# A change to a kernel

A Trainium2 kernel in raw Bass. Each change is traced through the code before it is run; then its result is given, and at the end why.

## The inputs

The reference program's inputs, by name, type and shape:

~~~text
L0_attn_x: float32 [1, 1024, 256]
L0_attn_W_c: float32 [256, 64]
L0_attn_W_cp: float32 [256, 192]
L0_attn_W_qc: float32 [192, 2048]
L0_attn_W_qr: float32 [192, 1024]
L0_attn_W_kc: float32 [64, 2048]
L0_attn_W_kr: float32 [256, 64]
L0_attn_W_v: float32 [64, 2048]
L0_attn_W_o: float32 [2048, 256]
L0_attn_W_idx: float32 [256, 1024]
L0_attn_W_gate: float32 [256, 8]
L0_attn_W_sq: float32 [128, 128]
L0_attn_W_sk: float32 [128, 128]
L0_attn_W_sv: float32 [128, 128]
L0_attn_W_iout: float32 [128, 256]
L0_ffn_gate_w: float32 [8, 256]
L0_ffn_expert_w: float32 [8, 256, 256]
L0_ffn_expert_b: float32 [8, 256]
~~~

## The kernel

This version passes the check below. Parts that the changes do not touch are left out, as marked.

~~~python
import numpy as np
import concourse.bass as bass
from concourse import mybir
from contextlib import ExitStack
F32 = mybir.dt.float32
F32R = mybir.dt.float32r
BF16 = mybir.dt.bfloat16
U32 = mybir.dt.uint32
ALU = mybir.AluOpType
ACT = mybir.ActivationFunctionType
AX = mybir.AxisListType
P = 128
T, D = 1024, 256
NT, KD = T // P, D // P
E, O = 8, 256
CHUNKS = E // 2
NH, DK, DR, DV = 16, 128, 64, 128
KV, QL = 64, 192
QK = QL // 2
PAIRS = NH // 2
IH, ID, TOPK = 8, 128, 8
SEL = IH * TOPK
GT = 4
SCALE = 1.0 / float(np.sqrt(DK + DR))
# ... lines 25 to 27 left out
BANK = 512
class Ring:
    def __init__(self, banks, full, free, order):
        self.banks, self.full, self.free = banks, full, free
        self.at = {key: i for i, key in enumerate(order)}
        self.n = len(order)
    def use(self, key):
        i = self.at[key]
        b = i % len(self.banks)
# ... lines 37 to 60 stand in the diff
    return v // 2 + 1
def chunks_of(v):
    return (tiles_of(v) + GT - 1) // GT
def loop_items():
    items = []
# ... lines 66 to 74 stand in the diff
    return items
LOOP_ITEMS = loop_items()
assert len(LOOP_ITEMS) % 2 == 0
def turn_items(g, pair_count=PAIRS):
    first, last = isinstance(g, int) and g == 0, isinstance(g, int) and g == pair_count - 1
    base = len(T_ORDER)
    before = [len([i for i in range(base) if i % 2 == b]) for b in range(2)]
    missing = [len([1 for n, it in enumerate(LOOP_ITEMS) if it[3] and (base + n) % 2 == b]) for b in range(2)]
# ... lines 83 to 90 stand in the diff
        out[u].append((kind, args, b, start + count[b]))
        count[b] += 1
    return out
def turn_tail():
    last = turn_items(PAIRS - 1)
    seen = [0, 0]
    for items in last.values():
        for _, _, b, prior in items:
# ... lines 99 to 102 left out
    for i, key in enumerate(order):
# ... lines 104 to 106 left out
def build(nc, a, out):
    ctx = ExitStack()
    with ctx:
        def sb(name, shape, dt=F32):
            return ctx.enter_context(nc.sbuf_tensor(name, shape, dt))
        def sb_over(name, shape, base, dt=F32R):
            return nc.alloc_sbuf_tensor_at(name, shape, dt, offset=base)
        def base():
            return (nc.sbuf_base + 31) // 32 * 32
        def sem(name):
            return ctx.enter_context(nc.semaphore(name))
        x = sb("x", [P, NT, D])
        whi = sb("whi", [P, CHUNKS, KD, 2 * O], F32R)
# ... lines 120 to 126 stand in the diff
        sd = sb("sd", [P, NT])
        rs0 = sb("rs0", [P, NT])
        rstd = sb("rstd", [P, NT])
        logits = sb("logits", [P, NT, E])
# ... lines 131 to 138 left out
        iota8 = sb("iota8", [P, NT, E])
        wq_room = sb("wq_room", [P, 2 * NH * P])
        wq = wq_room[0:QK, :].rearrange("p (k h n) -> p k h n", k=2, h=NH)
        wraw = wq_room[:, :].rearrange("p (c k n) -> p c k n", c=CHUNKS, k=KD)
# ... lines 143 to 158 stand in the diff
        probs = sb("probs", [P, 4, T])
        xn = probs[:, 0:2, :].rearrange("p a (t n) -> p (a t) n", n=D)
        xnT = probs[:, 2:4, :]
        xhi = sb_over("xhi", [P, KD, T], probs_base + 2 * T * 4)
# ... lines 163 to 167 left out
        ctxT = sb("ctxT", [P, PAIRS, T])
# ... lines 169 to 174 left out
        ident = sb("ident", [P, P])
# ... lines 176 to 178 left out
        iorow = sb("iorow", [1, O])
        early1 = pT1[:, :, :, :].rearrange("p h k n -> p (h k n)")
        wlo = [sb_over(f"wlo{f}", [P, CHUNKS, KD, 2 * O], at) for f, at in enumerate((ctxT_base, pT0_base))]
        wo = early1[:, 0:4096].rearrange("p (h n) -> p h n", h=NH)
        wvT = early1[:, 4096:5120].rearrange("p (h n) -> p h n", h=NH)
        wkcT = early1[:, 5120:6144].rearrange("p (h n) -> p h n", h=NH)
# ... lines 185 to 191 stand in the diff
        hotT = early2[0:SEL, 3072:4096]
        onehot = early2[:, 4096:4608].rearrange("p (t s) -> p t s", t=NT)
        gT = early2[0:IH, 4608:5632]
        rowsT = early2[:, 5632:5760].rearrange("p (k s) -> p k s", k=KD)
        selT = early2[:, 5760:5824]
        sqkT = early2[:, 5824:5952].rearrange("p (w s) -> p w s", w=2)
        sv = early2[0:SEL, 5952:6080]
        blockmask = early2[0:SEL, 6080:6144]
        groups = early2[0:SEL, 6144:6152]
        ssc = early2[0:SEL, 6152:6216]
        sp_ = early2[0:SEL, 6216:6280]
        smean = early2[0:SEL, 6280:6288]
        soutT = early2[:, 6288:6296]
        ioT = early2[:, 6296:6304]
# ... lines 206 to 209 left out
        snm = early2[0:SEL, 6329:6330]
        ssum = early2[0:SEL, 6330:6331]
        srs = early2[0:SEL, 6331:6332]
        sprob = early2[0:SEL, 6336:6400]
        S = [ctx.enter_context(nc.psum_tensor(f"S{i}", [P, 2 * BANK], F32)) for i in range(2)]
        TB = [ctx.enter_context(nc.psum_tensor(f"TB{i}", [P, BANK], F32)) for i in range(2)]
        M = ctx.enter_context(nc.psum_tensor("M", [P, BANK], F32))
        C = ctx.enter_context(nc.psum_tensor("C", [P, BANK], F32))
        YB = [S[i // 2][:, (i % 2) * BANK:(i % 2 + 1) * BANK] for i in range(4)]
# ... lines 219 to 223 left out
        gate_in, latent_in, absorb_in, rope_in = sem("gate_in"), sem("latent_in"), sem("absorb_in"), sem("rope_in")
        wo_in, index_in = sem("wo_in"), sem("index_in")
        ident_made, masks_made, iotas_made = sem("ident_made"), sem("masks_made"), sem("iotas_made")
        pool_step = sem("pool_step")
        dve_step = sem("dve_step")
        var_ready, sd_ready, xn_ready = sem("var_ready"), sem("sd_ready"), sem("xn_ready")
        gap_ready, egap_ready, wts_ready = sem("gap_ready"), sem("egap_ready"), sem("wts_ready")
        y_full, y_free = [sem(f"y_full{i}") for i in range(4)], [sem(f"y_free{i}") for i in range(4)]
        t_full, t_free = [sem(f"t_full{i}") for i in range(2)], [sem(f"t_free{i}") for i in range(2)]
        m_full, m_free, c_full, c_free = sem("m_full"), sem("m_free"), sem("c_full"), sem("c_free")
# ... lines 234 to 241 stand in the diff
        yr = Ring(YB, y_full, y_free, Y_ORDER)
        tr = Ring([TB[0], TB[1]], t_full, t_free, T_ORDER)
        mr = Ring([M], [m_full], [m_free], M_ORDER)
        cr = Ring([C], [c_full], [c_free], C_ORDER)
# ... lines 246 to 252 left out
        def t_use(key):
            if key in tr.at:
                return tr.use(key)
            b, prior = tail[key]
            return TB[b], t_full[b], t_free[b], prior
# ... lines 258 to 270 stand in the diff
            qt, h = v // 2, v % 2
            n = min(GT, tiles_of(v) - GT * c)
# ... lines 273 to 278 stand in the diff
            x_v = a["x"].rearrange("(t p) n -> p t n", p=P)
            for i in range(4):
                sp.dma_start(x[:, 2 * i:2 * i + 2, :], x_v[:, 2 * i:2 * i + 2, :]).then_inc(x_in[i], 16)
            sp.dma_start(wgate[:, :, :], a["gate_w"]).then_inc(gate_in, 16)
            sp.dma_start(bexp[:, :], a["expert_b"]).then_inc(gate_in, 16)
            for c in range(CHUNKS):
                sp.dma_start(wraw[:, c, :, :], a["expert_w"][:, c, :, :]).then_inc(wexp_in[c], 16)
            sp.dma_start(wqcT, a["W_qc"]).then_inc(absorb_in, 16)
            sp.dma_start(wkcT, a["W_kc"]).then_inc(absorb_in, 16)
            sp.dma_start(wvT, a["W_v"]).then_inc(wo_in, 16)
            sp.dma_start(wo, a["W_o"]).then_inc(wo_in, 16)
            sp.wait_ge(wlo_ready, CHUNKS)
            sp.dma_start(wq[:, :, :, KV:P], a["W_qr"]).then_inc(latent_in, 16)
# ... lines 292 to 299 stand in the diff
            sp.dma_start(widx_gate[:, :, :], a["W_gate"]).then_inc(index_in, 16)
            for n, name in enumerate(("W_sq", "W_sk", "W_sv", "W_iout")):
# ... lines 302 to 308 stand in the diff
            for i in range(4):
                use = c_use(("bias", 1, i))
                sp.wait_ge(use[2], use[3] + 1)
                sp.dma_start(out_v[:, 2 * i:2 * i + 2, :], x[:, 2 * i:2 * i + 2, :]).then_inc(out_done, 16)
            sp.wait_ge(out_done, 16 * 4)
        @block.gpsimd
        def _(pool):
            steps = [0]
            def settle(ins):
                ins.then_inc(pool_step, 1)
                steps[0] += 1
                pool.wait_ge(pool_step, steps[0])
# ... lines 321 to 325 left out
            def low_activations(f, i):
                pool.wait_ge(xhi_ready, 4 * f + i + 1)
                cols = slice(256 * i, 256 * i + 256)
# ... lines 329 to 358 left out
            pool.affine_select(out=bm, in_=bm, compare_op=ALU.is_ge, fill=MASKED, base=TOPK - 1,
                               pattern=[[TOPK, IH], [0, TOPK]], channel_multiplier=-1).then_inc(masks_made, 1)
            settle(pool.memset(groups, 1.0 / TOPK))
            settle(pool.affine_select(out=groups, in_=groups, compare_op=ALU.is_ge, fill=0.0, base=0,
                                      pattern=[[-TOPK, IH]], channel_multiplier=1))
            pool.affine_select(out=groups, in_=groups, compare_op=ALU.is_ge, fill=0.0, base=TOPK - 1,
                               pattern=[[TOPK, IH]], channel_multiplier=-1).then_inc(masks_made, 1)
# ... lines 366 to 407 stand in the diff
                for u in range(UNITS):
                    if u == 1 and not first:
# ... lines 410 to 417 stand in the diff
            body(PAIRS - 1)
            spread(2 * PAIRS - 1, 1)
            pool.wait_ge(c_full, c_group(PAIRS - 1, 0) + 1)
# ... lines 421 to 425 left out
        def _(act):
            def root(n, half):
                act.wait_ge(var_ready, 2 * n + half + 1)
                act.activation(sd[:, 4 * half:4 * half + 4], varE[:, 4 * half:4 * half + 4], ACT.Sqrt) \
                    .then_inc(sd_ready, 1)
            def drain(use, dst, src_of, scale=None):
                bank, full, free, prior = use
                act.wait_ge(full, prior + 1)
                if scale is None:
                    act.copy(dst, src_of(bank)).then_inc(free, 1)
                else:
                    act.activation(dst, src_of(bank), ACT.Copy, scale=scale).then_inc(free, 1)
# ... lines 438 to 440 left out
            def split_drain(f, n, i):
                bank, full, free, prior = t_use(("xnT", n, i))
                view = bank[:, :].rearrange("p (k n) -> p k n", k=KD)
# ... lines 444 to 471 left out
            for i in range(4):
                k, half = i // 2, i % 2
                drain(yr.use(("absorb_k", i)), wq[:, k, 8 * half:8 * half + 8, 0:KV],
                      lambda b: b[0:QK, :].rearrange("p (h n) -> p h n", h=8))
# ... lines 476 to 507 stand in the diff
                    qt, h = u // 2, u % 2
                    for kind, args, b, prior in items[u]:
                        if kind == "probsT" and args[1] == 1:
                            probsT_drain(drain, (TB[b], t_full[b], t_free[b], prior), *args)
                    act.wait_ge(negmax_ready, UNITS * g + u + 1)
# ... lines 513 to 525 stand in the diff
                body(g)
            body(PAIRS - 1)
            for v in (UNITS - 2, UNITS - 1):
                probsT_drain(drain, t_use(("probsT", v, 1)), v, 1)
            drain(t_use(("sumsT", 1)), rT[:, 1, :], lambda bank: bank[:, :])
# ... lines 531 to 533 left out
        def _(pe):
            def begin(use):
                bank, full, free, prior = use
                if not isinstance(prior, int) or prior > 0:
                    pe.wait_ge(free, prior)
                return bank
# ... lines 540 to 628 left out
            for i in range(4):
                use = yr.use(("absorb_v", i))
                bank = begin(use)
                for n in range(2):
                    for h in range(2):
                        head = 4 * i + 2 * n + h
                        mm = pe.matmul(bank[64 * h:64 * h + 64, n * O:(n + 1) * O], wvT[:, head, :], wo[:, head, :],
                                       start=True, stop=True)
# ... lines 637 to 643 stand in the diff
                bank = begin(use)
# ... lines 645 to 675 stand in the diff
            def sel_onehot():
                use, bank = index_step("onehot")
                pe.wait_ge(hot_ready, 1)
                for t in range(NT):
                    mm = pe.transpose(bank[:, t * SEL:(t + 1) * SEL], hotT[:, t * P:(t + 1) * P], ident[0:SEL, 0:SEL])
                mm.then_inc(use[1], 1)
            def sel_rows():
                use, bank = index_step("rows")
                for k in range(KD):
                    for t in range(NT):
                        mm = pe.matmul(bank[:, k * SEL:(k + 1) * SEL], xn[:, t, k * P:(k + 1) * P], onehot[:, t, :],
                                       start=(t == 0), stop=(t == NT - 1))
                mm.then_inc(use[1], 1)
            def sel_states():
# ... lines 690 to 695 left out
            def sel_qkv():
# ... lines 697 to 700 left out
            def sel_scores():
                use, bank = index_step("sscores")
                pe.matmul(bank[0:SEL, 0:SEL], sqkT[:, 0, :], sqkT[:, 1, :], start=True, stop=True).then_inc(use[1], 1)
            def sel_mean():
# ... lines 705 to 708 left out
            def sel_out():
                use, bank = index_step("sout")
                pe.matmul(bank[:, 0:IH], sv, smean, start=True, stop=True).then_inc(use[1], 1)
            def sel_io():
                use, bank = index_step("io")
                pe.matmul(bank[:, 0:IH], ws3[:, 3, :], soutT, start=True, stop=True).then_inc(use[1], 1)
            def sel_row():
                use, bank = index_step("io_row")
                pe.wait_ge(wosum_ready, 1)
                for h in range(IH):
                    mm = pe.matmul(bank[0:1, 0:O], ioT[:, h:h + 1], wosum[:, h, :], start=(h == 0), stop=(h == IH - 1))
                mm.then_inc(use[1], 1)
# ... lines 721 to 751 stand in the diff
                s = S[u % 2]
                for c in range(0, w, BANK):
                    n = min(BANK, w - c)
# ... lines 755 to 762 left out
            def probs_turn(use, v, c):
                bank = begin(use)
                n = min(GT, tiles_of(v) - GT * c)
                for k in range(n):
                    kt = GT * c + k
                    mm = pe.transpose(bank[:, k * P:(k + 1) * P], probs[:, v % 4, kt * P:(kt + 1) * P], ident[:, :])
                mm.then_inc(use[1], 1)
            def sums_turn(use, n):
                bank = begin(use)
                pe.wait_ge(rwide_ready, n + 1)
# ... lines 773 to 775 left out
            def pv(group, kt, prior):
                if kt == 0:
                    pe.wait_ge(c_free, prior)
# ... lines 779 to 800 stand in the diff
                first, last = isinstance(g, int) and g == 0, isinstance(g, int) and g == PAIRS - 1
                items = turn_items(g)
                for u in range(UNITS):
                    if not first or u >= 2:
                        pe.wait_ge(probs_ready, UNITS * g + u - 1)
# ... lines 806 to 811 stand in the diff
                    if u >= PV_AT[0]:
                        pv(0, u - PV_AT[0], c_group(g, 0))
                    if not first and u < PV0_LATE:
# ... lines 815 to 822 stand in the diff
            body(0)
            with pe.Fori(1, PAIRS - 1) as g:
# ... lines 825 to 855 left out
        def _(dve):
            steps = [0]
            def settle(ins):
                ins.then_inc(dve_step, 1)
                steps[0] += 1
                dve.wait_ge(dve_step, steps[0])
            def tick(ins):
                ins.then_inc(dve_step, 1)
                steps[0] += 1
# ... lines 865 to 920 left out
            def combine(f, t):
                for c in range(CHUNKS):
                    bank, full, free, prior = y_use(("y", f, t, c))
                    dve.wait_ge(full, prior + 1)
                    for e in range(2):
                        ins = dve.scalar_tensor_tensor(out=x[:, t, :], in0=bank[:, e * O:(e + 1) * O],
# ... lines 927 to 933 left out
            def add_bias(f, i):
                bank, full, free, prior = c_use(("bias", f, i))
                dve.wait_ge(full, prior + 1)
                ins = dve.tensor_tensor(x[:, 2 * i:2 * i + 2, :], bank[:, :].rearrange("p (t n) -> p t n", t=2),
# ... lines 938 to 956 left out
            combine(0, 7)
            add_bias(0, 3)
# ... lines 959 to 964 stand in the diff
                dve.tensor_copy(dst, src(bank)).then_inc(free, 1)
            for i in range(2):
                use = yr.use(("index_gate", i))
                dve.wait_ge(use[2], use[3] + 1)
# ... lines 969 to 1002 stand in the diff
                dve.tensor_copy(dst, src_of(bank)).then_inc(free, 1)
            def group_sums(group, n):
                dve.wait_ge(probs_ready, n)
                dve.reciprocal(rsum[:, group, :, :], sums[:, group, :, :]).then_inc(rsum_ready, 1)
# ... lines 1007 to 1015 left out
            def body(g):
                first = isinstance(g, int) and g == 0
                items = turn_items(g)
                for u in range(UNITS):
                    qt = u // 2
                    for kind, args, b, prior in items[u]:
                        if kind == "probsT" and args[1] == 0:
                            probsT_drain(drain, (TB[b], t_full[b], t_free[b], prior), *args)
                    dve.wait_ge(scores_ready, UNITS * g + u + 1)
                    if u >= MASK_ON_DVE:
                        diagonal = S[u % 2][:, P * qt:P * (qt + 1)]
                        dve.tensor_tensor(diagonal, diagonal, causal[:, :], ALU.add).then_inc(masked, 1)
# ... lines 1028 to 1033 stand in the diff
                    if u == 1 and not first:
                        group_sums(1, UNITS * g)
                    if u == 9:
# ... lines 1037 to 1051 left out
            def residual(t):
                bank, full, free, prior = y_use(("project", t))
                dve.wait_ge(full, prior + 1)
                ins = dve.tensor_tensor(x[:, t, :], bank[:, 0:O], x[:, t, :], ALU.add)
# ... lines 1056 to 1080 left out
def kernel(L0_attn_x, L0_attn_W_c, L0_attn_W_cp, L0_attn_W_qc, L0_attn_W_qr, L0_attn_W_kc, L0_attn_W_kr, L0_attn_W_v,
# ... lines 1082 to 1088 left out
    cos, sin = np.cos(freqs).astype(np.float32), np.sin(freqs).astype(np.float32)
    def np_(v):
        return np.asarray(v)
    def tiles(v, p):
        v = np_(v)
        return v.reshape(v.shape[0] // p, p, -1).transpose(1, 0, 2)
    data = {
# ... lines 1096 to 1101 left out
        "W_v": np_(L0_attn_W_v).reshape(KV, NH, DV).transpose(2, 1, 0),
        "W_o": np_(L0_attn_W_o).reshape(NH, DV, D).transpose(1, 0, 2),
        "W_qr": np_(L0_attn_W_qr).reshape(2, QK, NH, DR)[..., halves].transpose(1, 0, 2, 3),
# ... lines 1105 to 1112 stand in the diff
        "W_sk": np_(L0_attn_W_sk),
        "W_sv": np_(L0_attn_W_sv),
        "W_iout": np_(L0_attn_W_iout)[:, 0:DV],
# ... lines 1116 to 1126 left out
~~~

## The check

Each version is built for the chip and then run in the instruction-level simulator with its race detector on. The run must end, and the outputs must be finite and agree with the reference within bounds. A version can fail by a data race, a semaphore race, a deadlock, NaN or inf, wrong values, a read of memory that it has not written, or a refusal by the build. The simulator fills memory that was never written with NaN and refuses most reads of bytes that still belong to an earlier tile.

## Change 1, to the kernel above

~~~diff
--- before.py
+++ after.py
@@ -37,24 +37,23 @@
         return self.banks[b], self.full[b], self.free[b], i // len(self.banks)
 UNITS = 2 * NT
 LAG = 2
-Q_LAG = 5
-Q_LATE = (UNITS - Q_LAG) // 2 + 1
-Q_SLOTS = 4
-SEXP_AT = 5
+Q_OWN = {0: 0, 2: 1}
+Q_NEXT = {9: 0, 11: 1}
+SPLIT_AT = 5
+INDEX_AT = {"selected": 0, "sqkv": 1, "sscores": 2, "smean": 4, "sout": 5, "io": 6, "io_row": 7, "io_all": 8}
 R_AT = {1: 6, 0: 14}
 PV_AT = {1: 4, 0: UNITS - 2}
 PV0_LATE = GT - (UNITS - PV_AT[0])
 Y_ORDER = [("y", 0, t, c) for t in range(NT) for c in range(CHUNKS)] \
     + [("absorb_k", i) for i in range(4)] + [("absorb_v", i) for i in range(4)] \
-    + [(name, *i) for half in range(2)
-       for name, i in (("index_gate", (half,)), ("latent_kv", (half,)), ("latent_q", (0, half)), ("latent_q", (1, half)))]
+    + [("index_gate", half) for half in range(2)] + [("latent_kv", half) for half in range(2)] \
+    + [("latent_q", m, half) for half in range(2) for m in range(2)]
 Y_TAIL = [("project", t) for t in range(NT)] \
     + [("y", 1, t, c) for t in range(NT) for c in range(CHUNKS)]
 def ffn_turns(f, n):
     return [("xnT", n, 0), ("xnT", n, 1), ("wT", f, 0), ("xnT", n, 2), ("xnT", n, 3), ("wT", f, 1)]
-T_ORDER = ffn_turns(0, 0) + [("xnT", 1, i) for i in range(4)] + [("keysT", i) for i in range(2)] \
-    + [("queryT", j) for j in range(Q_LATE)]
-M_ORDER = [("gate", 0, 0), ("gate", 0, 1)] + [("query", j) for j in range(NT)]
+T_ORDER = ffn_turns(0, 0) + [("xnT", 1, i) for i in range(4)] + [("values",)]
+M_ORDER = [("gate", 0, 0), ("gate", 0, 1)] + [("query", h) for h in range(2)]
 C_ORDER = [("bias", 0, i) for i in range(4)] \
     + [(s,) for s in ("onehot", "rows", "selected", "sqkv", "sscores", "smean", "sout", "io", "io_row", "io_all")]
 def tiles_of(v):
@@ -66,9 +65,6 @@
     for u in range(UNITS):
         v = (u - LAG) % UNITS
         items += [(u, "probsT", (v, c), u < LAG) for c in range(chunks_of(v))]
-        if u % 2 == 1:
-            j = (u - Q_LAG) // 2 % NT
-            items.append((u, "queryT", (j,), False))
         for group, at in R_AT.items():
             if at == u:
                 items.append((u, "sumsT", (group,), group == 1))
@@ -83,8 +79,6 @@
     count, out = [0, 0], {u: [] for u in range(UNITS)}
     for n, (u, kind, args, needs_earlier) in enumerate(LOOP_ITEMS):
         if first and needs_earlier:
-            continue
-        if last and kind == "queryT" and args[0] < Q_LATE:
             continue
         b = (base + n) % 2
         start = before[b] if first else before[b] - missing[b] + g * (len(LOOP_ITEMS) // 2)
@@ -120,7 +114,9 @@
         wgate = sb("wgate", [P, KD, E])
         bexp = sb("bexp", [E, O])
         wts = sb("wts", [P, NT, E])
-        wT = sb("wT", [E, T])
+        rows = sb("rows", [P, T])
+        wT = rows[0:E, :]
+        cosT = rows[KV:P, :]
         stats = sb("stats", [P, NT, 6])
         mv = sb("mv", [P, NT, 2])
         varE = sb("varE", [P, NT])
@@ -143,16 +139,19 @@
         wcp = sb("wcp", [P, KD, QL])
         wkv = sb("wkv", [P, KD, P])
         widx_gate = sb("widx_gate", [P, KD, IH])
+        cpT_base = base()
         cpT_room = sb("cpT_room", [P, 2, T])
-        cpT = cpT_room[0:QK, :, :]
         xraw = cpT_room[:, :, :]
-        kf = sb("kf", [P, NT, P])
+        cp_hi = sb_over("cp_hi", [QK, 2, T], cpT_base)
+        cp_lo = sb("cp_lo", [QK, 2, T], F32R)
+        ws_hi = sb("ws_hi", [QK, 2, 2 * P], F32R)
+        ws_lo = sb("ws_lo", [QK, 2, 2 * P], F32R)
+        values = sb("values", [P, NT, KV])
         keysT = sb("keysT", [P, T])
-        qtok = sb("qtok", [P, Q_SLOTS, 2, P])
-        ropeA = sb("ropeA", [P, 4, DR])
-        ropeB = sb("ropeB", [P, 4, DR])
-        cosT = sb("cosT", [P, NT, DR])
-        sinT = sb("sinT", [P, NT, DR])
+        swapped_rows = sb("swapped", [P, BANK])
+        swapped = swapped_rows[KV:P, :]
+        turned = sb("turned", [P, BANK])[KV:P, :]
+        sinT = sb("sinT", [P, T])[KV:P, :]
         qT_base = base()
         qT = sb("qT", [P, 2, T])
         probs_base = base()
@@ -185,7 +184,7 @@
         wosum = early1[:, 6144:8192].rearrange("p (h n) -> p h n", h=IH)
         early0 = pT0[:, :, :, :].rearrange("p h k n -> p (h k n)")
         wqcT = early0[:, 0:3072].rearrange("p (h n) -> p h n", h=NH)
-        ws3 = early0[:, 3072:3584].rearrange("p (w n) -> p w n", w=4)
+        ws3 = ctxT[:, :, :].rearrange("p g n -> p (g n)")[:, 6400:6912].rearrange("p (w n) -> p w n", w=4)
         early2 = ctxT[:, :, :].rearrange("p g n -> p (g n)")
         widx = early2[:, 0:2048].rearrange("p (k n) -> p k n", k=KD)
         iotaT = early2[0:SEL, 2048:3072]
@@ -234,8 +233,7 @@
         index_listed, index_spread, hot_ready = sem("index_listed"), sem("index_spread"), sem("hot_ready")
         sscore_ready, sexp_ready, sprob_ready = sem("sscore_ready"), sem("sexp_ready"), sem("sprob_ready")
         wosum_ready = sem("wosum_ready")
-        key_roped = sem("key_roped")
-        query_roped = sem("query_roped")
+        cphi_ready, wshi_ready, wslo_ready, roped = sem("cphi_ready"), sem("wshi_ready"), sem("wslo_ready"), sem("roped")
         scores_ready, negmax_ready, probs_ready = sem("scores_ready"), sem("negmax_ready"), sem("probs_ready")
         rsum_ready, rwide_ready = sem("rsum_ready"), sem("rwide_ready")
         out_done = sem("out_done")
@@ -258,13 +256,19 @@
         def m_use(key):
             if key in mr.at:
                 return mr.use(key)
-            return M, m_full, m_free, mr.n + (PAIRS - 1) * NT + key[2]
+            return M, m_full, m_free, mr.n + (PAIRS - 1) * 4 + 2 + key[2]
         def c_use(key):
             if key in cr.at:
                 return cr.use(key)
             return C, c_full, c_free, cr.n + 2 * PAIRS + key[2]
-        def m_query(g, j):
-            return mr.n + g * NT + j
+        def rotation(g, i):
+            return 4 + g * 4 + i
+        def queries_at(u, g):
+            if u in Q_OWN:
+                return Q_OWN[u], Q_OWN[u], 1
+            if u in Q_NEXT and not (isinstance(g, int) and g == PAIRS - 1):
+                return 2 + Q_NEXT[u], Q_NEXT[u], 0
+            return None
         def c_group(g, group):
             return cr.n + 2 * g + group
         def probsT_drain(drain, use, v, c):
@@ -273,6 +277,7 @@
             pT = pT0 if qt < GT else pT1
             drain(use, pT[:, h, GT * c:GT * c + n, P * (qt % GT):P * (qt % GT + 1)],
                   lambda b: b[:, 0:n * P].rearrange("p (k n) -> p k n", k=n))
+        wq_cols = wq.rearrange("p k h n -> p k (h n)")
         block = ctx.enter_context(nc.Block())
         @block.sync
         def _(sp):
@@ -292,8 +297,8 @@
             sp.dma_start(wcp[:, :, :], a["W_cp"]).then_inc(latent_in, 16)
             sp.dma_start(wkv[:, :, 0:KV], a["W_c"]).then_inc(latent_in, 16)
             sp.dma_start(wkv[:, :, KV:P], a["W_kr"]).then_inc(latent_in, 16)
-            sp.dma_start(cosT[:, :, :], a["cos"]).then_inc(rope_in, 16)
-            sp.dma_start(sinT[:, :, :], a["sin"]).then_inc(rope_in, 16)
+            sp.dma_start(cosT, a["cos"]).then_inc(rope_in, 16)
+            sp.dma_start(sinT, a["sin"]).then_inc(rope_in, 16)
             use = y_use(("y", 0, NT - 1, CHUNKS - 1))
             sp.wait_ge(use[1], use[3] + 1)
             sp.dma_start(widx, a["W_idx"]).then_inc(index_in, 16)
@@ -302,7 +307,7 @@
                 sp.dma_start(ws3[:, n, :], a[name]).then_inc(index_in, 16)
             sp.wait_ge(index_listed, 1)
             sp.dma_start(idxp, gidf).then_inc(index_spread, 16)
-            sp.wait_ge(m_full, mr.n + (PAIRS - 1) * NT)
+            sp.wait_ge(wslo_ready, PAIRS)
             for c in range(CHUNKS):
                 sp.dma_start(wraw[:, c, :, :], a["expert_w"][:, c, :, :]).then_inc(wexp_again[c], 16)
             out_v = out.rearrange("(t p) n -> p t n", p=P)
@@ -366,42 +371,37 @@
             pool.wait_ge(wo_in, 32)
             wo_p = wo.rearrange("p (i two) n -> p i two n", two=2)
             pool.tensor_tensor(wosum, wo_p[:, :, 0, :], wo_p[:, :, 1, :], ALU.add).then_inc(wosum_ready, 1)
-            def rope(view, cos, sin, n, done):
-                h = DR // 2
-                pool.tensor_tensor(ropeA[:, 0:n, :], view, cos, ALU.mult).then_inc(pool_step, 1)
-                pool.tensor_tensor(ropeB[:, 0:n, 0:h], view[:, :, h:DR], sin[:, :, 0:h], ALU.mult).then_inc(pool_step, 1)
-                pool.tensor_tensor(ropeB[:, 0:n, h:DR], view[:, :, 0:h], sin[:, :, h:DR], ALU.mult).then_inc(pool_step, 1)
-            def rope_add(view, n, done):
-                pool.tensor_tensor(view, ropeA[:, 0:n, :], ropeB[:, 0:n, :], ALU.add).then_inc(done, 1)
+            pool.wait_ge(wosum_ready, 1)
+            def rotate(dst, half, n):
+                cols = slice(BANK * half, BANK * (half + 1))
+                pool.tensor_tensor(turned, dst, cosT[:, cols], ALU.mult).then_inc(pool_step, 1)
+                pool.tensor_tensor(swapped, swapped, sinT[:, cols], ALU.mult).then_inc(pool_step, 1)
+                pool.wait_ge(pool_step, step_base + 2 + 2 * n)
+                pool.tensor_tensor(dst, turned, swapped, ALU.add).then_inc(roped, 1)
+                pool.wait_ge(roped, n + 1)
+            step_base = steps[0]
             pool.wait_ge(rope_in, 32)
             for i in range(2):
-                view = kf[:, 4 * i:4 * i + 4, KV:P]
                 use = yr.use(("latent_kv", i))
                 pool.wait_ge(use[2], use[3] + 1)
-                if i:
-                    pool.wait_ge(key_roped, i)
-                rope(view, cosT[:, 4 * i:4 * i + 4, :], sinT[:, 4 * i:4 * i + 4, :], 4, key_roped)
-                steps[0] += 3
-                pool.wait_ge(pool_step, steps[0])
-                rope_add(view, 4, key_roped)
-            pool.wait_ge(key_roped, 2)
-            step_base = steps[0]
-            def query_rope(n, j):
-                view = qtok[:, j % Q_SLOTS, :, KV:P]
-                tab = [t[:, j, :].unsqueeze(1).to_broadcast([P, 2, DR]) for t in (cosT, sinT)]
-                pool.wait_ge(m_free, mr.at[("query", 0)] + 1 + n)
-                if not isinstance(n, int) or n > 0:
-                    pool.wait_ge(query_roped, n)
-                rope(view, tab[0], tab[1], 2, query_roped)
-                pool.wait_ge(pool_step, step_base + 3 + 3 * n)
-                rope_add(view, 2, query_roped)
+                rotate(keysT[KV:P, BANK * i:BANK * (i + 1)], i, i)
+            def low_query_weights(pair):
+                pool.wait_ge(wshi_ready, pair + 1)
+                pool.tensor_tensor(ws_lo[:, :, :], wq_cols[:, :, bass.ds(pair * 2 * P, 2 * P)], ws_hi[:, :, :].bitcast(F32),
+                                   ALU.subtract).then_inc(wslo_ready, 1)
+                pool.wait_ge(wslo_ready, pair + 1)
+            def query_rotate(n, h, half):
+                pool.wait_ge(m_free, n - 2 + len(M_ORDER) - 2 + 1)
+                rotate(qT[KV:P, h, BANK * half:BANK * (half + 1)], half, n)
             def spread(n, group):
                 pool.wait_ge(rsum_ready, n + 1)
                 wide = rsum[:, group, :, :].unsqueeze(3).to_broadcast([P, GT, 2, 64])
                 one = ones[:, 0:1].unsqueeze(2).unsqueeze(3).to_broadcast([P, GT, 2, 64])
                 pool.tensor_tensor(rwide[:, :, :, :], wide, one, ALU.mult).then_inc(rwide_ready, 1)
-            for j in range(NT):
-                query_rope(j, j)
+                pool.wait_ge(rwide_ready, n + 1)
+            low_query_weights(0)
+            for h in range(2):
+                query_rotate(2 + h, h, 0)
             def body(g):
                 last = isinstance(g, int) and g == PAIRS - 1
                 first = isinstance(g, int) and g == 0
@@ -410,8 +410,11 @@
                         spread(2 * g - 1, 1)
                     if u == 9:
                         spread(2 * g, 0)
-                    if u % 2 == 0 and not last:
-                        query_rope(NT + g * NT + u // 2, u // 2)
+                    if queries_at(u, g):
+                        i, h, half = queries_at(u, g)
+                        query_rotate(rotation(g, i), h, half)
+                    if u == SPLIT_AT and not last:
+                        low_query_weights(g + 1)
             body(0)
             with pool.Fori(1, PAIRS - 1) as g:
                 body(g)
@@ -476,32 +479,40 @@
             for i in range(4):
                 drain(yr.use(("absorb_v", i)), absV[:, 2 * i:2 * i + 2, :],
                       lambda b: b[:, :].rearrange("p (h n) -> p h n", h=2))
+            def copy_swapped(use, dst, n, scale=1.0):
+                bank, full, free, prior = use
+                act.wait_ge(full, prior + 1)
+                act.activation(dst, bank[:, :], ACT.Copy, scale=scale)
+                if not isinstance(n, int) or n > 0:
+                    act.wait_ge(roped, n)
+                h = KV + DR // 2
+                act.activation(swapped_rows[h:P, :], bank[KV:h, :], ACT.Copy, scale=scale)
+                act.activation(swapped_rows[KV:h, :], bank[h:P, :], ACT.Copy, scale=scale).then_inc(free, 1)
+            root(1, 1)
             for half in range(2):
-                if half == 1:
-                    root(1, 1)
                 for i in range(2):
                     xnT_drain(1, 2 * half + i)
+            for half in range(2):
                 drain(yr.use(("index_gate", half)), gT[:, BANK * half:BANK * (half + 1)], lambda b: b[0:IH, :])
-                drain(yr.use(("latent_kv", half)), kf[:, 4 * half:4 * half + 4, :],
-                      lambda b: b[:, :].rearrange("p (t n) -> p t n", t=4))
+            for half in range(2):
+                copy_swapped(yr.use(("latent_kv", half)), keysT[:, BANK * half:BANK * (half + 1)], half, SCALE)
+            for half in range(2):
                 for m in range(2):
-                    drain(yr.use(("latent_q", m, half)), cpT[:, m, BANK * half:BANK * (half + 1)], lambda b: b[0:QK, :])
-            for i in range(2):
-                drain(tr.use(("keysT", i)), keysT[:, BANK * i:BANK * (i + 1)], lambda b: b[:, :])
-            def query_copy(prior, j):
-                act.wait_ge(m_full, prior + 1)
-                act.copy(qtok[:, j % Q_SLOTS, :, :], M[:, 0:2 * P].rearrange("p (h n) -> p h n", h=2)).then_inc(m_free, 1)
-            def queryT_drain(use, j):
-                drain(use, qT[:, :, P * j:P * (j + 1)],
-                      lambda b: b[:, 0:2 * P].rearrange("p (h n) -> p h n", h=2), scale=SCALE)
-            for j in range(NT):
-                query_copy(mr.use(("query", j))[3], j)
-                if j >= 2:
-                    queryT_drain(tr.use(("queryT", j - 2)), j - 2)
-                if j == SEXP_AT:
-                    act.wait_ge(sscore_ready, 1)
-                    act.activation(sp_, ssc, ACT.Exp, bias=snm, accum_out=ssum).then_inc(sexp_ready, 1)
+                    bank, full, free, prior = yr.use(("latent_q", m, half))
+                    act.wait_ge(full, prior + 1)
+                    act.copy(cp_hi[:, m, BANK * half:BANK * (half + 1)], bank[0:QK, :]).then_inc(cphi_ready, 1)
+            def high_query_weights(pair):
+                act.copy(ws_hi[:, :, :], wq_cols[:, :, bass.ds(pair * 2 * P, 2 * P)]).then_inc(wshi_ready, 1)
+            act.wait_ge(latent_in, 16 * 4)
+            high_query_weights(0)
+            drain(t_use(("values",)), values[:, :, :], lambda b: b[:, :].rearrange("p (t n) -> p t n", t=NT),
+                  scale=1.0 / SCALE)
+            def query_copy(n, h, half):
+                copy_swapped((M, m_full, m_free, n - 2 + len(M_ORDER) - 2), qT[:, h, BANK * half:BANK * (half + 1)], n)
+            for h in range(2):
+                query_copy(2 + h, h, 0)
             def body(g):
+                first = isinstance(g, int) and g == 0
                 last = isinstance(g, int) and g == PAIRS - 1
                 items = turn_items(g)
                 for u in range(UNITS):
@@ -513,13 +524,17 @@
                     act.activation(probs[:, u % 4, 0:P * (qt + 1)], S[u % 2][:, 0:P * (qt + 1)], ACT.Exp,
                                    bias=negmax[:, u % 4:u % 4 + 1],
                                    accum_out=sums[:, qt // GT, qt % GT, h:h + 1]).then_inc(probs_ready, 1)
-                    if h == 0 and not last:
-                        query_copy(m_query(g, qt), qt)
+                    if queries_at(u, g):
+                        i, head, half = queries_at(u, g)
+                        query_copy(rotation(g, i), head, half)
+                    if u == SPLIT_AT and not last:
+                        high_query_weights(g + 1)
+                    if first and u == INDEX_AT["sscores"]:
+                        act.wait_ge(sscore_ready, 1)
+                        act.activation(sp_, ssc, ACT.Exp, bias=snm, accum_out=ssum).then_inc(sexp_ready, 1)
                     for kind, args, b, prior in items[u]:
                         use = (TB[b], t_full[b], t_free[b], prior)
-                        if kind == "queryT":
-                            queryT_drain(use, args[0])
-                        elif kind == "sumsT":
+                        if kind == "sumsT":
                             drain(use, rT[:, args[0], :], lambda bank: bank[:, :])
             body(0)
             with act.Fori(1, PAIRS - 1) as g:
@@ -637,7 +652,7 @@
                 mm.then_inc(use[1], 1)
             for half in range(2):
                 xnT_turn(1, half)
-                cols = slice(BANK * half, BANK * (half + 1))
+            for half in range(2):
                 xnT_wait(1, 2 * half)
                 xnT_wait(1, 2 * half + 1)
                 use = yr.use(("index_gate", half))
@@ -645,31 +660,33 @@
                 if half == 0:
                     pe.wait_ge(index_in, 16 * 6)
                 for k in range(KD):
-                    mm = pe.matmul(bank[0:IH, :], widx_gate[:, k, :], xnT[:, k, cols], start=(k == 0), stop=(k == KD - 1))
-                mm.then_inc(use[1], 1)
+                    mm = pe.matmul(bank[0:IH, :], widx_gate[:, k, :], xnT[:, k, BANK * half:BANK * (half + 1)],
+                                   start=(k == 0), stop=(k == KD - 1))
+                mm.then_inc(use[1], 1)
+            pe.wait_ge(latent_in, 16 * 4)
+            for half in range(2):
                 use = yr.use(("latent_kv", half))
                 bank = begin(use)
-                if half == 0:
-                    pe.wait_ge(latent_in, 16 * 4)
-                for t in range(4):
-                    for k in range(KD):
-                        mm = pe.matmul(bank[:, t * P:(t + 1) * P], xnT[:, k, (4 * half + t) * P:(4 * half + t + 1) * P],
-                                       wkv[:, k, :], start=(k == 0), stop=(k == KD - 1))
-                mm.then_inc(use[1], 1)
+                for k in range(KD):
+                    mm = pe.matmul(bank, wkv[:, k, :], xnT[:, k, BANK * half:BANK * (half + 1)],
+                                   start=(k == 0), stop=(k == KD - 1))
+                mm.then_inc(use[1], 1)
+            for half in range(2):
                 for m in range(2):
                     use = yr.use(("latent_q", m, half))
                     bank = begin(use)
                     for k in range(KD):
-                        mm = pe.matmul(bank[0:QK, :], wcp[:, k, m * QK:(m + 1) * QK], xnT[:, k, cols],
+                        mm = pe.matmul(bank[0:QK, :], wcp[:, k, m * QK:(m + 1) * QK], xnT[:, k, BANK * half:BANK * (half + 1)],
                                        start=(k == 0), stop=(k == KD - 1))
                     mm.then_inc(use[1], 1)
+            use = t_use(("values",))
+            bank = begin(use)
             for i in range(2):
-                use = tr.use(("keysT", i))
-                bank = begin(use)
-                pe.wait_ge(key_roped, i + 1)
-                for t in range(4):
-                    mm = pe.transpose(bank[:, t * P:(t + 1) * P], kf[:, 4 * i + t, :], ident[:, :])
-                mm.then_inc(use[1], 1)
+                kv = yr.use(("latent_kv", i))
+                pe.wait_ge(kv[2], kv[3] + 1)
+            for t in range(NT):
+                mm = pe.transpose(bank[:, t * KV:(t + 1) * KV], keysT[0:KV, t * P:(t + 1) * P], ident[0:KV, 0:KV])
+            mm.then_inc(use[1], 1)
             def index_step(name):
                 use = cr.use((name,))
                 return use, begin(use)
@@ -721,31 +738,26 @@
             def sel_all():
                 use, bank = index_step("io_all")
                 pe.matmul(bank[:, 0:O], ones[0:1, :], iorow[:, :], start=True, stop=True).then_inc(use[1], 1)
-            def query(prior, pair, j):
-                pe.wait_ge(m_free, prior)
-                cols = wq[:, :, :, :].rearrange("p k h n -> p k (h n)")
+            def query(n, h, half):
+                pe.wait_ge(m_free, n - 2 + len(M_ORDER) - 2)
+                cols = slice(BANK * half, BANK * (half + 1))
+                heads = slice(P * h, P * (h + 1))
                 for k in range(2):
-                    mm = pe.matmul(M[:, 0:2 * P], cpT[:, k, j * P:(j + 1) * P],
-                                   cols[:, k, bass.ds(pair * 2 * P, 2 * P)], start=(k == 0), stop=(k == 1))
+                    pe.matmul(M[:, :], ws_hi[:, k, heads], cp_hi[:, k, cols], start=(k == 0), stop=False)
+                    pe.matmul(M[:, :], ws_hi[:, k, heads], cp_lo[:, k, cols], start=False, stop=False)
+                    mm = pe.matmul(M[:, :], ws_lo[:, k, heads], cp_hi[:, k, cols], start=False, stop=(k == 1))
                 mm.then_inc(m_full, 1)
-            def query_turn(use, n, j):
-                bank = begin(use)
-                pe.wait_ge(query_roped, n + 1)
-                for h in range(2):
-                    mm = pe.transpose(bank[:, h * P:(h + 1) * P], qtok[:, j % Q_SLOTS, h, :], ident[:, :])
-                mm.then_inc(use[1], 1)
             for half in range(2):
                 for m in range(2):
                     use = yr.use(("latent_q", m, half))
                     pe.wait_ge(use[2], use[3] + 1)
-            index_steps = (sel_onehot, sel_rows, sel_states, sel_qkv, sel_scores, sel_mean, sel_out, sel_io)
-            for j in range(NT):
-                query(mr.use(("query", j))[3], 0, j)
-                if j >= 2:
-                    query_turn(tr.use(("queryT", j - 2)), j - 2, j - 2)
-                index_steps[j]()
-            sel_row()
-            sel_all()
+            pe.wait_ge(wslo_ready, 1)
+            query(2, 0, 0)
+            query(3, 1, 0)
+            sel_onehot()
+            sel_rows()
+            index_steps = {"selected": sel_states, "sqkv": sel_qkv, "sscores": sel_scores, "smean": sel_mean,
+                           "sout": sel_out, "io": sel_io, "io_row": sel_row, "io_all": sel_all}
             def scores(g, u):
                 qt, h = u // 2, u % 2
                 w = P * (qt + 1)
@@ -779,22 +791,20 @@
                 pT, kts = (pT0, GT) if group == 0 else (pT1, NT)
                 q0 = max(0, kt - GT * group) * P
                 for h in range(2):
-                    mm = pe.matmul(C[64 * h:64 * h + 64, q0:BANK], kf[:, kt, 0:KV], pT[:, h, kt, q0:BANK],
+                    mm = pe.matmul(C[64 * h:64 * h + 64, q0:BANK], values[:, kt, :], pT[:, h, kt, q0:BANK],
                                    start=(kt == 0), stop=(kt == kts - 1))
                 if kt == kts - 1:
                     mm.then_inc(c_full, 1)
             for i in range(4):
                 pe.wait_ge(y_free[i], y_base)
-            pe.wait_ge(tr.use(("keysT", 0))[2], tr.use(("keysT", 0))[3] + 1)
-            pe.wait_ge(tr.use(("keysT", 1))[2], tr.use(("keysT", 1))[3] + 1)
+            pe.wait_ge(tr.use(("values",))[2], tr.use(("values",))[3] + 1)
+            use = cr.use(("rows",))
+            pe.wait_ge(use[2], use[3] + 1)
             pe.wait_ge(masks_made, 5)
             def turn(g, kind, args, b, prior):
                 use = (TB[b], t_full[b], t_free[b], prior)
                 if kind == "probsT":
                     probs_turn(use, *args)
-                elif kind == "queryT":
-                    j = args[0]
-                    query_turn(use, NT * g + j if j >= Q_LATE else NT * (g + 1) + j, j)
                 else:
                     sums_turn(use, 2 * g - 1 if args[0] == 1 else 2 * g)
             def body(g):
@@ -806,6 +816,8 @@
                     probs_items = [it for it in items[u] if it[0] == "probsT"]
                     for item in probs_items[:1]:
                         turn(g, *item)
+                    if u in (0, 1, 8, 9):
+                        pe.wait_ge(roped, rotation(g, {0: -2, 1: -1, 8: 0, 9: 1}[u]) + 1)
                     scores(g, u)
                     if not first and PV_AT[1] <= u < PV_AT[1] + NT:
                         pv(1, u - PV_AT[1], c_group(g - 1, 1))
@@ -815,8 +827,15 @@
                         pv(0, u + GT - PV0_LATE, c_group(g - 1, 0))
                     for item in probs_items[1:]:
                         turn(g, *item)
-                    if u % 2 == 0 and not last:
-                        query(m_query(g, u // 2), g + 1, u // 2)
+                    if queries_at(u, g):
+                        i, h, half = queries_at(u, g)
+                        if i == 2:
+                            pe.wait_ge(wslo_ready, g + 2)
+                        query(rotation(g, i), h, half)
+                    if first:
+                        for name, at in INDEX_AT.items():
+                            if at == u:
+                                index_steps[name]()
                     for item in items[u]:
                         if item[0] != "probsT":
                             turn(g, *item)
@@ -959,6 +978,12 @@
             norm_stats(1, 1)
             norm_apply(1, 0)
             norm_apply(1, 1)
+            def low_query_latent(m, half):
+                bank, full, free, prior = yr.use(("latent_q", m, half))
+                cols = slice(BANK * half, BANK * (half + 1))
+                dve.wait_ge(cphi_ready, 2 * half + m + 1)
+                dve.tensor_tensor(cp_lo[:, m, cols], bank[0:QK, :], cp_hi[:, m, cols].bitcast(F32), ALU.subtract) \
+                    .then_inc(free, 1)
             def take(name, dst, src):
                 bank, full, free, prior = cr.use((name,))
                 dve.wait_ge(full, prior + 1)
@@ -969,34 +994,47 @@
             settle(dve.max(gtop, gT))
             settle(dve.max_index(gidx, gtop, gT))
             dve.tensor_copy(gidf, gidx).then_inc(index_listed, 1)
+            for half in range(2):
+                for m in range(2):
+                    low_query_latent(m, half)
             dve.wait_ge(index_spread, 16)
             dve.wait_ge(iotas_made, 2)
             dve.tensor_scalar(hotT, iotaT, idxp, None, ALU.is_equal).then_inc(hot_ready, 1)
             take("onehot", onehot, lambda b: b[:, :].rearrange("p (t s) -> p t s", t=NT))
             take("rows", rowsT, lambda b: b[:, 0:KD * SEL].rearrange("p (k s) -> p k s", k=KD))
-            take("selected", selT, lambda b: b[:, 0:SEL])
-            bank, full, free, prior = cr.use(("sqkv",))
-            dve.wait_ge(full, prior + 1)
-            tick(dve.tensor_copy(sv, bank[0:SEL, P:2 * P]))
-            dve.tensor_copy(sqkT, bank[:, 0:2 * SEL].rearrange("p (w s) -> p w s", w=2)).then_inc(free, 1)
-            bank, full, free, prior = cr.use(("sscores",))
-            dve.wait_ge(full, prior + 1)
-            dve.wait_ge(masks_made, 5)
-            dve.scalar_tensor_tensor(out=ssc, in0=bank[0:SEL, 0:SEL], scalar=1.0 / float(np.sqrt(ID)), in1=blockmask,
-                                     op0=ALU.mult, op1=ALU.add).then_inc(free, 1)
-            dve.wait_ge(free, prior + 1)
-            dve.tensor_reduce(snm, ssc, AX.X, ALU.max, negate=True).then_inc(sscore_ready, 1)
-            dve.wait_ge(sexp_ready, 1)
-            settle(dve.reciprocal(srs, ssum))
-            dve.tensor_scalar(sprob, sp_, srs, None, ALU.mult).then_inc(sprob_ready, 1)
-            take("smean", smean, lambda b: b[0:SEL, 0:IH])
-            take("sout", soutT, lambda b: b[:, 0:IH])
-            take("io", ioT, lambda b: b[:, 0:IH])
-            take("io_row", iorow[:, :], lambda b: b[0:1, 0:O])
-            bank, full, free, prior = cr.use(("io_all",))
-            dve.wait_ge(full, prior + 1)
-            dve.tensor_tensor(x[:, :, :], x[:, :, :], bank[:, 0:O].unsqueeze(1).to_broadcast([P, NT, O]), ALU.add) \
-                .then_inc(free, 1)
+            def index_step(name):
+                if name == "selected":
+                    take("selected", selT, lambda b: b[:, 0:SEL])
+                elif name == "sqkv":
+                    bank, full, free, prior = cr.use(("sqkv",))
+                    dve.wait_ge(full, prior + 1)
+                    tick(dve.tensor_copy(sv, bank[0:SEL, P:2 * P]))
+                    dve.tensor_copy(sqkT, bank[:, 0:2 * SEL].rearrange("p (w s) -> p w s", w=2)).then_inc(free, 1)
+                elif name == "sscores":
+                    bank, full, free, prior = cr.use(("sscores",))
+                    dve.wait_ge(full, prior + 1)
+                    dve.wait_ge(masks_made, 5)
+                    dve.scalar_tensor_tensor(out=ssc, in0=bank[0:SEL, 0:SEL], scalar=1.0 / float(np.sqrt(ID)),
+                                             in1=blockmask, op0=ALU.mult, op1=ALU.add).then_inc(free, 1)
+                    dve.wait_ge(free, prior + 1)
+                    dve.tensor_reduce(snm, ssc, AX.X, ALU.max, negate=True).then_inc(sscore_ready, 1)
+                elif name == "probabilities":
+                    dve.wait_ge(sexp_ready, 1)
+                    settle(dve.reciprocal(srs, ssum))
+                    dve.tensor_scalar(sprob, sp_, srs, None, ALU.mult).then_inc(sprob_ready, 1)
+                elif name == "smean":
+                    take("smean", smean, lambda b: b[0:SEL, 0:IH])
+                elif name == "sout":
+                    take("sout", soutT, lambda b: b[:, 0:IH])
+                elif name == "io":
+                    take("io", ioT, lambda b: b[:, 0:IH])
+                elif name == "io_row":
+                    take("io_row", iorow[:, :], lambda b: b[0:1, 0:O])
+                else:
+                    bank, full, free, prior = cr.use(("io_all",))
+                    dve.wait_ge(full, prior + 1)
+                    dve.tensor_tensor(x[:, :, :], x[:, :, :], bank[:, 0:O].unsqueeze(1).to_broadcast([P, NT, O]), ALU.add) \
+                        .then_inc(free, 1)
             def drain(use, dst, src_of):
                 bank, full, free, prior = use
                 dve.wait_ge(full, prior + 1)
@@ -1028,6 +1066,10 @@
                         dve.wait_ge(masked, (UNITS - MASK_ON_DVE) * g + u - MASK_ON_DVE + 1)
                     dve.tensor_reduce(negmax[:, u % 4:u % 4 + 1], S[u % 2][:, 0:P * (qt + 1)], AX.X, ALU.max,
                                       negate=True).then_inc(negmax_ready, 1)
+                    if first:
+                        for name, at in (*INDEX_AT.items(), ("probabilities", INDEX_AT["smean"] - 1)):
+                            if at == u:
+                                index_step(name)
                     if u == PV0_LATE and not first:
                         b0 = sums_before(g)
                         context(g - 1, 0, c_group(g - 1, 0), b0)
@@ -1105,8 +1147,8 @@
         "W_cp": tiles(L0_attn_W_cp, P),
         "W_c": tiles(L0_attn_W_c, P),
         "W_kr": tiles(np_(L0_attn_W_kr)[:, halves], P),
-        "cos": tiles(np.concatenate([cos, cos], axis=1), P),
-        "sin": tiles(np.concatenate([-sin, sin], axis=1), P),
+        "cos": np.concatenate([cos, cos], axis=1).T,
+        "sin": np.concatenate([-sin, sin], axis=1).T,
         "W_idx": tiles(L0_attn_W_idx, P),
         "W_gate": tiles(L0_attn_W_gate, P),
         "W_sq": np_(L0_attn_W_sq),
~~~

### Trace

1. The hunks, in order.
- Constants and orders: `Q_OWN`, `Q_NEXT`, `SPLIT_AT`, `INDEX_AT`; `Y_ORDER` regrouped; `T_ORDER` ends in `("values",)`; `M_ORDER` has two queries. `queryT` leaves the loop items.
- SBUF: `rows` holds `wT` and `cosT`; `cp_hi` lies over `cpT_room`; new `cp_lo`, `ws_hi`, `ws_lo`, `values`, `swapped`, `turned`, wider `sinT`; `kf`, `qtok`, `ropeA/B` go. `ws3` moves from `pT0` to `ctxT` columns 6400:6912.
- Semaphores: `cphi_ready`, `wshi_ready`, `wslo_ready`, `roped`. Helpers `rotation`, `queries_at`, `m_use`.
- SP: cos and sin destinations; the expert reload waits on `wslo_ready`.
- Pool: `rotate`, `low_query_weights`, `query_rotate`, a wait in `spread`.
- ACT: `copy_swapped`, `cp_hi`, `high_query_weights`, `values`; the index exponential moves into body(0).
- PE: transposed latents, split query products, index steps and `roped` waits in the body.
- DVE: `low_query_latent`, index steps in body(0). Host: cos and sin transposed.

2. Ring Y. 32 expert uses and 8 absorb uses put `index_gate` at 40 and 41 (banks 0, 1), `latent_kv` at 42 and 43 (banks 2, 3), `latent_q` at 44 to 47 in order (m,half) = (0,0), (1,0), (0,1), (1,1). PE issues the same order. Each use is freed once: gate by ACT, kv by the last activation of `copy_swapped`, q by `low_query_latent`. The ring has 48 uses, 12 a bank. Counts agree.

3. Ring T. The base is 6+4+1 = 11. Loop items: 24 chunks plus 2 sums = 26, so the evenness assertion holds, 13 a bank per turn. In turn 0 the skipped items keep their parity through `(base + n) % 2`, and `missing` takes them off for g ≥ 1. `values` is index 10, bank 0, prior 5. The tail's lines are partly left out; nothing printed contradicts them.

4. Ring M. `len(M_ORDER)` is 4, so query n has prior `n - 2 + 4 - 2` = n. n = 2 follows two gate uses; n = 3 is next; `rotation(0,0)` = 4; g = 3 gives 16 to 19; the last turn gives 32 and 33 only. Total 34 before the last two gate uses, and `m_use` gives 4 + 28 + 2 = 34. Pool waits `m_free` at n + 1, the copy of that query.

5. Does `rotate` count correctly? It adds two to `pool_step` per call and waits for `step_base + 2 + 2 * n`; n runs 0, 1 (keys), 2, 3, then 4 onward without gaps. Its add therefore sees both products, and `roped` ends at n + 1. The second product is in place on `swapped`, the first writes `turned`; the previous call ended in `wait_ge(roped, n + 1)`, so neither overwrites an input still in use, even across Q7 cores.

6. `copy_swapped` increments only on its third activation, yet Pool reads `dst` from the first. Is that a race? The Trainium skill's PSUM page says the ScalarE queue is strict FIFO and that engine-attached updates fire on completion. It does not say in so many words that completion of a later activation covers an earlier one. One-engine FIFO makes the order plausible. This stays a small residual risk.
`swapped_rows` is rewritten after `wait_ge(roped, n)`, when the previous add is done. The halves: partitions 96:128 take bank 64:96 and the reverse; the first half is multiplied by -sin, the second by sin, as the deleted rope did. All starts are 64 or 96.

7. Weight splits. ACT reads `wq` after `wait_ge(latent_in, 16 * 4)`, covering W_qr, W_cp, W_c and W_kr. The absorb part was written by ACT itself; PE's `absorb_v` in the same banks began only after those frees, and ACT has since waited for its full count, so that read is ordered.
At u = 5 ACT overwrites `ws_hi`. The last readers are the queries at u = 0 and 2; ACT has waited `m_full` for both. Pool writes `ws_lo` after `wshi_ready`, hence also after them. The first query from the new weights, i = 2 at u = 9, has `pe.wait_ge(wslo_ready, g + 2)`, the value set by pair g + 1. Pair 0 plus seven loop splits gives 8 = PAIRS, which SP awaits before reloading `wraw` over `wq`. The last Pool subtraction follows the last ACT read, so the earlier reload is safe.

8. `cp_hi`, `cp_lo`. ACT copies on the full count; DVE waits `cphi_ready` at 2*half+m+1, the ACT order, then subtracts and frees. DVE's PSUM access follows ACT's, so there is no bank collision. PE waits all four frees before any query. DVE takes one PSUM input, and both inputs start in quadrant 0. `cp_hi` is 96 by 2 by 1024 over equal space.

9. The query: `ws_hi` columns P*h give 128 outputs, moving width 512, one bank. Six matmuls have one start and one stop. hi·hi + hi·lo + lo·hi drops only the small lo·lo. The scale moved to the keys; `values` drains with `1.0 / SCALE`, restoring the latent. `keysT[0:KV]` is read by PE for the transposes while Pool rotates partitions 64:128, disjoint.

10. Is `qT` overwritten early? Half 0 (qt 0 to 3, u 0 to 7) is refilled at u = 9 and 11, after ACT's exp at u = 9 proved scores 9 done. Half 1 is refilled at u = 0 and 2 of the next turn, after scores u = 0 there. Readers: u = 0, 1 wait `rotation(g,-2)` and `rotation(g,-1)`, which are i = 2, 3 of turn g-1; for g = 0 they are n = 2, 3. u = 8, 9 wait i = 0, 1. All waits match.

11. Index work inside body(0). `xn` lies in probs slots 0 and 1; PE waits for the `rows` free before scores, so exp cannot overwrite it first. `wosum`, in `pT1`, is read at u = 7; `pT1` is first drained for v = 8 at u = 10. `ws3` was in `pT0`, drained from u = 2, but is now in `ctxT`, whose first printed context write is in turn 1; `sprob` ends at 6400 and `wlo0` at 4096, so the printed views do not overlap.
C order: each take happens in the u of its PE step. sscores at u = 2, ACT's exp after its u = 2 query copy, DVE probabilities at u = 3, smean at u = 4. `io_all` at u = 8 precedes pv at u = 14, whose prior is 14 = 4 + 10.

12. Deadlock? Prelude: PE kv, ACT copy of half 0, Pool rotates, ACT half 1 waits `roped` 1, ACT then copies q and high weights, Pool low weights, PE query 2. No back edge. In the loop Pool goes u = 0 rotate, u = 1 spread, u = 2 rotate, u = 5 split, u = 9 spread and rotate, u = 11 rotate. The spreads need DVE at the same u, which needs earlier exponentials and, ahead of them in its queue, PE's scores of that u. PE itself waits on `roped` for the u = 0, 2 rotations at u = 8, 9. ACT at u = 11 needs the u = 9 rotation, which needs ACT's own copy at u = 9. No cycle.

13. Space. Removed: 4096+4096+4096+1024+1024+2048+2048 = 18432 bytes. Added: 4096+8192+2048+2048+2048+2048+2048+4096 = 26624. Growth is 8192 a partition. Left-out allocations prevent a total; the large printed tensors already come to about 182 KiB, with smaller ones to add, against about 208 KiB usable. This remains a risk without a printed line against it.

14. Weighing. No certain fault appears. The riskiest new access is the overwrite of `ws_hi` at u = 5 beside queries still using it; ACT's `act.wait_ge(full, prior + 1)` at u = 2 closes it. Residual risks are the unseen space total and the uncounted first activations of step 6. The forecast is that it passes.

Verdict before the run: it passes the check (chance of passing: 77 in 100).

### Result

The version passed the check.

## Why change 1 passed

A near version failed with a data race:

~~~text
RaceCondition: Serialization hazard (Pool instruction with Q7 core 4 reading SBUF partitions 64-79 then Pool instruction with Q7 core 0 reading SBUF partitions 64-79): the earlier instruction is Pool instruction #28 and engine Pool is only synchronized with Pool instructions through #26 when the current instruction issues; two Q7 cores both reading, or both writing, the same 16 SBUF partitions at the same time can corrupt data and hang the Pool engine (seen on trn2 hardware). Make the Pool engine wait for the earlier instruction's completion before it issues the current one.
Earlier instruction:
[cut]
~~~

From that version to this one:

~~~diff
--- before.py
+++ after.py
@@ -372,4 +372,5 @@
             wo_p = wo.rearrange("p (i two) n -> p i two n", two=2)
             pool.tensor_tensor(wosum, wo_p[:, :, 0, :], wo_p[:, :, 1, :], ALU.add).then_inc(wosum_ready, 1)
+            pool.wait_ge(wosum_ready, 1)
             def rotate(dst, half, n):
                 cols = slice(BANK * half, BANK * (half + 1))
@@ -389,4 +390,5 @@
                 pool.tensor_tensor(ws_lo[:, :, :], wq_cols[:, :, bass.ds(pair * 2 * P, 2 * P)], ws_hi[:, :, :].bitcast(F32),
                                    ALU.subtract).then_inc(wslo_ready, 1)
+                pool.wait_ge(wslo_ready, pair + 1)
             def query_rotate(n, h, half):
                 pool.wait_ge(m_free, n - 2 + len(M_ORDER) - 2 + 1)
@@ -397,4 +399,5 @@
                 one = ones[:, 0:1].unsqueeze(2).unsqueeze(3).to_broadcast([P, GT, 2, 64])
                 pool.tensor_tensor(rwide[:, :, :, :], wide, one, ALU.mult).then_inc(rwide_ready, 1)
+                pool.wait_ge(rwide_ready, n + 1)
             low_query_weights(0)
             for h in range(2):
~~~

The easiest place to break was Pool's change of start partition. `rotate` works on `keysT[KV:P, ...]`, `turned`, `swapped` and the tables, all starting at 64, so core 0 serves partitions 64-79. `wosum` and `spread` start at 0, as does the 96-partition subtraction in `low_query_weights`; there core 4 serves 64-79. The deleted `rope` used 128-partition views, so the mapping did not change.

The rule comes from the message: two cores both reading, or both writing, the same 16 partitions need a completion wait between the instructions. The Trainium skill's GPSIMD page adds that consecutive Pool instructions are no barrier between cores.

The near version lacked exactly three lines: `pool.wait_ge(wosum_ready, 1)`, `pool.wait_ge(wslo_ready, pair + 1)` and `pool.wait_ge(rwide_ready, n + 1)`. Its message has core 4, then core 0, reading 64-79, with Pool instruction #28 earlier and synchronization only through #26. The pair is likely the `wosum` addition and the first `rotate`; the message names no line. Removing either other wait alone is not run.

The counts fit: the subtraction for `pair` is increment `pair + 1`, and spread `n` is increment n + 1. In the other direction `pool.wait_ge(roped, n + 1)` ends each `rotate`.

The trace in hindsight. The pass was reached without its main reason. No step tested Pool's change of start partition. Step 1 listed only "a wait in `spread`", omitting the waits after `wosum` and `low_query_weights`. Step 5's "even across Q7 cores" covered successive `rotate` calls, all starting at 64, and not a start-0 instruction before one. Step 14 ranked the `ws_hi` overwrite riskiest, though the near run failed on Pool.

The recounted ring totals, the 34 uses of M before the last two gate uses (two gate uses and 32 queries) and 8192 bytes of growth hold. Step 13's 182 KiB and step 3's tail rested on left-out lines. The pass settles the space doubt, and that this simulated run reported no race for step 6's first activation; it does not settle the chip.

To carry over. When a change moves Pool work to operands with another start partition, recompute which Q7 core serves each 16 partitions and check for a completion wait or an explicit drain between Pool instructions in which different cores read, or write, the same 16 partitions, in both directions, even when both only read.
